# A change to a kernel

A Trainium2 kernel in raw Bass for eight cores. Each change is traced through the code before it is run; then its result is given, and at the end why.

## The inputs

From the reference program:

~~~python
kernel_name = 'mk_xattn_seq_d4_seqx_r4_e7bea6'
~~~

The reference program's inputs, by name, type and shape, before any split over the cores:

~~~text
x: float32 [8, 112, 256]
ctx_1024: float32 [8, 375, 256]
L0_xattn_sa_wq: float32 [256, 256]
L0_xattn_sa_bq: float32 [256]
L0_xattn_sa_wk: float32 [256, 256]
L0_xattn_sa_bk: float32 [256]
L0_xattn_sa_wv: float32 [256, 256]
L0_xattn_sa_bv: float32 [256]
L0_xattn_sa_wo: float32 [256, 256]
L0_xattn_sa_bo: float32 [256]
L0_xattn_ca_wq: float32 [256, 256]
L0_xattn_ca_bq: float32 [256]
L0_xattn_ca_wk: float32 [256, 256]
L0_xattn_ca_bk: float32 [256]
L0_xattn_ca_wv: float32 [256, 256]
L0_xattn_ca_bv: float32 [256]
L0_xattn_ca_wo: float32 [256, 256]
L0_xattn_ca_bo: float32 [256]
L0_xattn_ln1_g: float32 [256]
L0_xattn_ln1_b: float32 [256]
L0_xattn_ln2_g: float32 [256]
L0_xattn_ln2_b: float32 [256]
L0_xattn_ln3_g: float32 [256]
L0_xattn_ln3_b: float32 [256]
L0_xattn_router_w: float32 [256, 8]
L0_xattn_router_b: float32 [8]
L0_xattn_e_w1: float32 [8, 256, 1024]
L0_xattn_e_b1: float32 [8, 1024]
L0_xattn_e_w2: float32 [8, 1024, 256]
L0_xattn_e_b2: float32 [8, 256]
L1_xattn_ln1_g: float32 [256]
L1_xattn_ln1_b: float32 [256]
L1_xattn_ln2_g: float32 [256]
L1_xattn_ln2_b: float32 [256]
L1_xattn_ln3_g: float32 [256]
L1_xattn_ln3_b: float32 [256]
L1_xattn_a1_wq: float32 [256, 256]
L1_xattn_a1_wk: float32 [256, 256]
L1_xattn_a1_wv: float32 [256, 256]
L1_xattn_a1_wo: float32 [256, 256]
L1_xattn_a1_bo: float32 [256]
L1_xattn_a2_wq: float32 [256, 256]
L1_xattn_a2_wk: float32 [256, 256]
L1_xattn_a2_wv: float32 [256, 256]
L1_xattn_a2_wo: float32 [256, 256]
L1_xattn_a2_bo: float32 [256]
L1_xattn_ff_w1: float32 [256, 2048]
L1_xattn_ff_b1: float32 [2048]
L1_xattn_ff_w2: float32 [1024, 256]
L1_xattn_ff_b2: float32 [256]
L1_xattn_d_q1: float32 [1]
L1_xattn_d_k1: float32 [1]
L1_xattn_d_v1: float32 [1]
L1_xattn_d_w1: float32 [1]
L1_xattn_d_q2: float32 [1]
L1_xattn_d_k2: float32 [1]
L1_xattn_d_v2: float32 [1]
L1_xattn_d_w2: float32 [1]
L2_xattn_ln_g: float32 [256]
L2_xattn_ln_b: float32 [256]
L2_xattn_wq: float32 [256, 1024]
L2_xattn_bq: float32 [1024]
L2_xattn_wkv: float32 [256, 2048]
L2_xattn_bkv: float32 [2048]
L2_xattn_wo: float32 [1024, 256]
L2_xattn_bo: float32 [256]
L3_xattn_ln1_g: float32 [256]
L3_xattn_ln1_b: float32 [256]
L3_xattn_attn_qkv_w: float32 [768, 256]
L3_xattn_attn_qkv_b: float32 [768]
L3_xattn_attn_proj_w: float32 [256, 256]
L3_xattn_attn_proj_b: float32 [256]
L3_xattn_ln2_g: float32 [256]
L3_xattn_ln2_b: float32 [256]
L3_xattn_q_w: float32 [256, 256]
L3_xattn_q_b: float32 [256]
L3_xattn_k_w: float32 [256, 256]
L3_xattn_k_b: float32 [256]
L3_xattn_v_w: float32 [256, 256]
L3_xattn_v_b: float32 [256]
L3_xattn_ca_proj_w: float32 [256, 256]
L3_xattn_ca_proj_b: float32 [256]
L3_xattn_ln3_g: float32 [256]
L3_xattn_ln3_b: float32 [256]
L3_xattn_fc_w: float32 [1024, 256]
L3_xattn_fc_b: float32 [1024]
L3_xattn_proj_w: float32 [256, 1024]
L3_xattn_proj_b: float32 [256]
~~~

## The kernel

This version passes the check below. Parts that the changes do not touch are left out, as marked.

~~~python
import math
from contextlib import ExitStack
import concourse.bass as bass
from concourse import mybir
F32 = mybir.dt.float32
BF16 = mybir.dt.bfloat16
F16 = mybir.dt.float16
U32 = mybir.dt.uint32
ALU = mybir.AluOpType
ACT = mybir.ActivationFunctionType
AX = mybir.AxisListType
NCORES = 8
T, D, M = 112, 256, 375
H = 16
HD, HD2 = D // H, 64
HT = 8
KT = D // 128
C, MC = 3, M // 3
E, FF = 8, 1024
FT = FF // 128
NG, GM = 2, FT // 2
MAGIC = 1.5 * 2.0 ** 23
EPS = 1e-5
NRING = 4
NP = 5
NT = 3
SLOTS = 4
HOME = [0, 1, 2, 3, "ff", "attn", 0, 1]
SLOT = KT * FF + FT * D
COLS = {}
# ... lines 31 to 39 left out
    ("L1_xattn_d_q1", 1), ("L1_xattn_d_k1", 1), ("L1_xattn_d_v1", 1), ("L1_xattn_d_w1", 1),
    ("L1_xattn_d_q2", 1), ("L1_xattn_d_k2", 1), ("L1_xattn_d_v2", 1), ("L1_xattn_d_w2", 1),
    ("L0_xattn_ln1_g", 2), ("L0_xattn_ln1_b", 2), ("L0_xattn_ln2_g", 2), ("L0_xattn_ln2_b", 2),
    ("head_masks", 8), ("head_masks_scaled", 8), ("wide_masks_scaled", 2),
]:
    COLS[_name] = (sum(n for _, n in COLS.values()), _n)
NCOL = sum(n for _, n in COLS.values())
ROWS = {name: i for i, name in enumerate([
    "L0_xattn_sa_bo", "L0_xattn_ca_bo", "L0_xattn_ln1_g", "L0_xattn_ln1_b", "L0_xattn_ln2_g", "L0_xattn_ln2_b",
    "L0_xattn_ln3_g", "L0_xattn_ln3_b", "L1_xattn_a1_bo", "L1_xattn_a2_bo", "L1_xattn_ff_b2", "L2_xattn_bo",
    "L3_xattn_attn_proj_b", "L3_xattn_ca_proj_b", "L3_xattn_proj_b"])}
NROW = len(ROWS)
WEIGHTS = {
    "L0_xattn_sa_wq": (D, D, False), "L0_xattn_sa_wk": (D, D, False), "L0_xattn_sa_wv": (D, D, False),
    "L0_xattn_sa_wo": (D, D, False), "L0_xattn_ca_wq": (D, D, False), "L0_xattn_ca_wk": (D, D, False),
    "L0_xattn_ca_wv": (D, D, False), "L0_xattn_ca_wo": (D, D, False), "L0_xattn_router_w": (D, E, False),
    "L1_xattn_a1_wq": (D, D, False), "L1_xattn_a1_wk": (D, D, False), "L1_xattn_a1_wv": (D, D, False),
    "L1_xattn_a1_wo": (D, D, False), "L1_xattn_a2_wq": (D, D, False), "L1_xattn_a2_wk": (D, D, False),
    "L1_xattn_a2_wv": (D, D, False), "L1_xattn_a2_wo": (D, D, False), "L1_xattn_ff_w1": (D, 2 * FF, False),
    "L1_xattn_ff_w2": (FF, D, False), "L2_xattn_wq": (D, H * HD2, False), "L2_xattn_wkv": (D, 2 * H * HD2, False),
    "L2_xattn_wo": (H * HD2, D, False), "L3_xattn_attn_qkv_w": (D, 3 * D, True), "L3_xattn_attn_proj_w": (D, D, True),
    "L3_xattn_q_w": (D, D, True), "L3_xattn_k_w": (D, D, True), "L3_xattn_v_w": (D, D, True),
    "L3_xattn_ca_proj_w": (D, D, True), "L3_xattn_fc_w": (D, FF, True), "L3_xattn_proj_w": (FF, D, True)}
class Layer:
    def __init__(self, name, kind, pre=None, res=None, quant=None, causal=False, cross=False, replace=False, **w):
        self.name, self.kind, self.pre, self.res = name, kind, pre, res
        self.quant, self.causal, self.cross, self.replace, self.w = quant, causal, cross, replace, w
        self.wide = kind == "wide"
        self.hd = HD2 if self.wide else HD
        self.per = 1 if cross else 4
        self.slots = H // self.per
        self.keys = M if cross else T
        self.chunk, self.chunks = (MC, C) if cross else (T, 1)
        self.halves = 2
L0SA = Layer("L0sa", "attn", res="L0_xattn_sa_bo", causal=True,
             q=("L0_xattn_sa_wq", 0), k=("L0_xattn_sa_wk", 0), v=("L0_xattn_sa_wv", 0), o=("L0_xattn_sa_wo", 0),
             bq=("L0_xattn_sa_bq", 0), bk=("L0_xattn_sa_bk", 0), bv=("L0_xattn_sa_bv", 0))
L0CA = Layer("L0ca", "attn", pre=("L0_xattn_ln1_g", "L0_xattn_ln1_b"), replace=True, res="L0_xattn_ca_bo", cross=True,
             q=("L0_xattn_ca_wq", 0), k=("L0_xattn_ca_wk", 0), v=("L0_xattn_ca_wv", 0), o=("L0_xattn_ca_wo", 0),
             bq=("L0_xattn_ca_bq", 0), bk=("L0_xattn_ca_bk", 0), bv=("L0_xattn_ca_bv", 0))
ROUTE = Layer("route", "route", pre=("L0_xattn_ln2_g", "L0_xattn_ln2_b"), replace=True)
L0LN = Layer("L0ln", "norm", pre=("L0_xattn_ln3_g", "L0_xattn_ln3_b"))
L1A1 = Layer("L1a1", "attn", pre=("L1_xattn_ln1_g", "L1_xattn_ln1_b"), res="L1_xattn_a1_bo", quant=1,
             q=("L1_xattn_a1_wq", 0), k=("L1_xattn_a1_wk", 0), v=("L1_xattn_a1_wv", 0), o=("L1_xattn_a1_wo", 0))
L1A2 = Layer("L1a2", "attn", pre=("L1_xattn_ln2_g", "L1_xattn_ln2_b"), res="L1_xattn_a2_bo", quant=2, cross=True,
             q=("L1_xattn_a2_wq", 0), k=("L1_xattn_a2_wk", 0), v=("L1_xattn_a2_wv", 0), o=("L1_xattn_a2_wo", 0))
L1FF = Layer("L1ff", "geglu", pre=("L1_xattn_ln3_g", "L1_xattn_ln3_b"), res="L1_xattn_ff_b2",
             w1=("L1_xattn_ff_w1", 0), w2=("L1_xattn_ff_w2", 0), b1=("L1_xattn_ff_b1", 0))
L2AT = Layer("L2at", "wide", pre=("L2_xattn_ln_g", "L2_xattn_ln_b"), res="L2_xattn_bo", causal=True,
             q=("L2_xattn_wq", 0), k=("L2_xattn_wkv", 0), v=("L2_xattn_wkv", H * HD2), o=("L2_xattn_wo", 0),
             bq=("L2_xattn_bq", 0), bk=("L2_xattn_bkv", 0), bv=("L2_xattn_bkv", 8))
L3SA = Layer("L3sa", "attn", pre=("L3_xattn_ln1_g", "L3_xattn_ln1_b"), res="L3_xattn_attn_proj_b", causal=True,
             q=("L3_xattn_attn_qkv_w", 0), k=("L3_xattn_attn_qkv_w", D), v=("L3_xattn_attn_qkv_w", 2 * D),
             o=("L3_xattn_attn_proj_w", 0), bq=("L3_xattn_attn_qkv_b", 0), bk=("L3_xattn_attn_qkv_b", 2),
             bv=("L3_xattn_attn_qkv_b", 4))
L3CA = Layer("L3ca", "attn", pre=("L3_xattn_ln2_g", "L3_xattn_ln2_b"), res="L3_xattn_ca_proj_b", cross=True,
             q=("L3_xattn_q_w", 0), k=("L3_xattn_k_w", 0), v=("L3_xattn_v_w", 0), o=("L3_xattn_ca_proj_w", 0),
             bq=("L3_xattn_q_b", 0), bk=("L3_xattn_k_b", 0), bv=("L3_xattn_v_b", 0))
L3FF = Layer("L3ff", "gelu", pre=("L3_xattn_ln3_g", "L3_xattn_ln3_b"), res="L3_xattn_proj_b",
             w1=("L3_xattn_fc_w", 0), w2=("L3_xattn_proj_w", 0), b1=("L3_xattn_fc_b", 0))
OPEN = [L3SA, L3CA, L3FF]
LAYERS = [L0SA, L0CA, ROUTE, L0LN, L1A1, L1A2, L1FF, L2AT, L3SA, L3CA, L3FF]
BEFORE = {L.name: LAYERS[i - 1] for i, L in enumerate(LAYERS) if i}
SELF_ORDER = {
    "plain": "k0 q0 k1 s0 mx0 q1 s1 mx1 ex0 ex1 v s2 mx2 ve tp0 s3 mx3 rs0 te0 ex2 | tp1 av0 te1 ex3 | tp2 av1 te2 fin0 rs1 |"
             " tp3 av2 te3 tro0 | av3 |",
    "wide": "q0 q1 s0 mx0 q2 s1 mx1 ex0 q3 ex1 s2 mx2 tp0 s3 mx3 rs0 te0 ex2 | tp1 av0 te1 ex3 | tp2 av1 te2 fin0 rs1 |"
            " tp3 av2 te3 tro0 | av3 wh |",
    "quant": "k0 q0 v s0 mx0 s1 mx1 ve ex0 k1 q1 rc0 ex1 s2 mx2 sp0 rc1 s3 mx3 tp0 ex2 sp1 te0 | ex3 rc2 tp1 av0 sp2 te1 |"
             " rc3 tp2 av1 sp3 te2 fin0 | tp3 av2 te3 tro0 | av3 |",
}
def attention_steps(L, gap=(), after=(), fill=()):
    fill = list(fill)
    out = ([("ln", L)] if L.pre else []) + list(gap)
    if L in OPEN:
        out.append(("beat", L, 2))
    out += [("trx", L, 0), ("trx", L, 1), ("xb", L)]
    if L in OPEN:
        out.append(("beat", L, 2))
    out += list(after)
    if L.cross:
        out += [("q", L, 0), ("qm", L, 0, 0)]
        if L in OPEN:
            out.append(("beat", L, 5))
        later = {1: [("qm", L, 0, 1), ("q", L, 1)], 4: [("qm", L, 1, 0)], 6: [("qm", L, 1, 1)]}
        lags = ([("s", 0), ("mx", 1), ("ex", 2), ("rc", 3), ("sp", 4), ("tp", 5), ("te", 6), ("av", 7)] if L.quant else
                [("s", 0), ("mx", 1), ("ex", 2), ("tp", 3), ("te", 4), ("av", 5)])
        half = L.slots // L.halves
        for i in range(L.slots + lags[-1][1]):
            out += [(kind, L, i - lag) for kind, lag in lags if 0 <= i - lag < L.slots]
            out += later.get(i, [])
            n = i - lags[-1][1]
            if not L.quant and i in (half + 2, L.slots + 2):
                out.append(("rs", L, i // half - 1))
            if n == half:
                out.append(("fin", L, 0))
            if n == half + 1:
                out.append(("tro", L, 0))
            if n == half + 3:
                out.append(("wh", L))
            if fill:
                out += fill.pop(0)
    else:
        for part in SELF_ORDER["wide" if L.wide else "quant" if L.quant else "plain"].split("|"):
            for word in part.split():
                kind = word.rstrip("0123456789")
                out.append((kind, L) + ((int(word[len(kind):]),) if len(kind) < len(word) else ()))
            out += fill.pop(0) if fill else []
    out += [x for f in fill for x in f]
    last = [("fin", L, 1), ("tro", L, 1), ("wo", L)]
    if L in (L0CA, L3CA):
        last[2:2] = [("beat", L, 2)]
        last[0:0] = [("beat", L, 3)]
    return out + ([] if L.cross or L.wide else [("wh", L)]) + last
def hidden_steps(L, gap=(), after=(), fill=()):
    fill = list(fill)
    out = [("ln", L)] + list(gap)
    if L in OPEN:
        out.append(("beat", L, 9))
    out += [("trx", L, 0), ("trx", L, 1), ("xb", L)]
    if L in OPEN:
        out.append(("beat", L, 2))
    out += list(after)
    for m in range(FT + 2):
        if m < FT:
            out += [("fg", L, m), ("fa", L, m)] if L.kind == "geglu" else [("fa", L, m)]
        if m >= 2:
            out.append(("f2", L, m - 2))
        if fill:
            out += fill.pop(0)
    return out + [("fx", L)]
def expert_steps(fill):
    out, groups = [], [(e, g) for e in range(E) for g in range(NG)]
    for i in range(len(groups) + 1):
        if i < len(groups):
            out.append(("eh", None) + groups[i])
        if i >= 1:
            e, g = groups[i - 1]
            out.append(("ey", None, e, g))
            if g == NG - 1:
                out.append(("ew", None, e))
            if i == 1:
                out.append(("rtp", ROUTE))
            if e < E - 1:
                out.append(("ws", None, e + 1, g))
            if i == 1:
                out.append(("rtw", ROUTE))
        out += fill.get(i, [])
    return out
def context(L):
    keys = [[("kc", L, mt), ("kce", L, mt)] for mt in range(KT)]
    values = [[("vc", L, c), ("vce", L, c)] for c in range(C)]
    return keys, values
def network_steps():
    k0, v0 = context(L0CA)
    k1, v1 = context(L1A2)
    k3, v3 = context(L3CA)
    k2 = [[("k2", L2AT, mt), ("k2e", L2AT, mt)] for mt in range(8)]
    v2 = [[("v2", L2AT, h), ("v2e", L2AT, h)] for h in range(4)]
    out = attention_steps(L0SA, after=[("cols", None), ("tables", None)], fill=[k0[0], k0[1], v0[0]])
    out += attention_steps(L0CA, gap=[v0[1][0], v0[2][0]], after=[v0[1][1], v0[2][1]], fill=[[] for _ in range(17)] + [[("bt", ROUTE)]])
    out.insert(out.index(("wo", L0CA)), ("ws", None, 0, 0))
    out += [("tab", None, "gelu"), ("ln", ROUTE), ("beat", ROUTE, 9), ("trx", ROUTE, 0), ("trx", ROUTE, 1), ("beat", ROUTE, 2),
            ("xb", ROUTE), ("ws", None, 0, 1)]
    beside = {0: [("rt1", ROUTE)], 2: [("rt2", ROUTE)], 3: [("rt3", ROUTE), ("cl", L2AT)], 5: [("cln", L2AT)], 6: [("ctr", L2AT, 0)], 7: [("ctr", L2AT, 1)]}
# ... lines 205 to 211 left out
    out += attention_steps(L2AT, gap=k2[6] + k2[7] + [v3[0][0]], after=[v3[0][1]])
    out += attention_steps(L3SA, gap=[v3[1][0]], after=[v3[1][1]])
    out += attention_steps(L3CA, gap=[v3[2][0]], after=[v3[2][1]])
    out += [("tab", None, "gelu")]
    out += hidden_steps(L3FF)
    return out
RING = {"trx", "ctr", "q", "k", "v", "kc", "vc", "k2", "v2", "s", "tro", "wo", "fg", "fa", "eh", "bt", "rt1", "rt2", "rt3"}
EMPTIED_BY = {"v": "ve", "kc": "kce", "vc": "vce", "k2": "k2e", "v2": "v2e", "s": "ex"}
class Plan:
    def __init__(self):
        self.steps = network_steps()
        self.ring = self.order(lambda k, L: k in RING)
        self.slot = self.order(lambda k, L: k == "s")
        self.norm = self.order(lambda k, L: k in ("ln", "cl"))
        self.normed = self.order(lambda k, L: k == "ln")
# ... lines 227 to 229 left out
        self.raw_mask = self.order(lambda k, L: k == "k" and bool(L.quant))
        self.masked_q = self.order(lambda k, L: k == "qm")
        self.summed = self.order(lambda k, L: k == "rc")
        self.quant_max = self.order(lambda k, L: k == "mx" and bool(L.quant))
# ... lines 234 to 245 left out
    def order(self, wanted):
        out = {}
        for st in self.steps:
            if wanted(st[0], st[1]):
                out[self.key(st)] = len(out)
        return out
    @staticmethod
    def key(st):
        return (st[0], st[1].name if st[1] else "moe") + st[2:]
D_NAMES = ["L1_xattn_d_q1", "L1_xattn_d_k1", "L1_xattn_d_v1", "L1_xattn_d_w1",
           "L1_xattn_d_q2", "L1_xattn_d_k2", "L1_xattn_d_v2", "L1_xattn_d_w2"]
def network(nc, t, out):
    plan = Plan()
    steps, key_of = plan.steps, plan.key
    with ExitStack() as ctx:
        def sb(name, shape, dt=F32):
            return ctx.enter_context(nc.sbuf_tensor(name, shape, dt))
        def sem(name):
            return ctx.enter_context(nc.semaphore(name))
        def bank(name, dt=F32):
            return ctx.enter_context(nc.psum_tensor(name, [128, 512 if dt == F32 else 1024], dt))
# ... lines 267 to 274 left out
        magic_masked = sb("magic_masked", [128, HT])
        neghalf = sb("neghalf", [128, 1])
        wide_bias = sb("wide_bias", [128, 8, 2])
        touched = sb("touched", [128, 1])
        def col(name, i=0, n=1):
            return cols[:, COLS[name][0] + i:COLS[name][0] + i + n]
        def row(name):
            return rows[:, ROWS[name], :]
# ... lines 283 to 289 left out
        def span(buf, at, k, n):
            return buf[:, at:at + k * n].rearrange("p (k n) -> p k n", k=k)
# ... lines 292 to 304 left out
        LATE = [(2, L1_ATTN), (3, ["L2_xattn_wkv"]), ("ff", ["L1_xattn_ff_w1", "L1_xattn_ff_w2"]),
# ... lines 306 to 318 left out
        cT, ctok, cnT = sb("cT", [128, KT, M]), sb("ctok", [T, D]), sb("cnT", [128, KT, T])
        stats, mv, nrm = sb("stats", [T, 2, 6]), sb("mv", [T, 2, 2]), sb("nrm", [T, 2, 2])
        qT = sb("qT", [128, 8, T])
        qS = sb("q_split", [128, KT, 2, T], F16)
# ... lines 323 to 334 left out
        P = sb("P", [128, NP, 4 * T])
        w2_low = sb("w2_low", [128, FT * D], F16)
        PT = sb("P_turned", [128, NT, 2 * 4 * T + 16], F16)
        PTI = PT[:].bitcast(BF16)
# ... lines 339 to 341 left out
        OT = sb("OT", [128, 8, T])
# ... lines 343 to 358 left out
        TP = [bank(f"turned{i}") for i in range(2)]
        O = [bank(f"attn_out{i}") for i in range(2)]
        Y = O
        s = {n: sem(n) for n in [
            "ident_in", "cols_in", "half_in", "x_in", "ctx_in", "ctok_in", "rows_in", "route_in", "tables_done", "rows_done", "pad_done",
            "ring_full", "xb_done", "pool_chain", "dve_chain", "act_chain", "stat_done", "rstd_done", "xn_done", "ctok_normed",
            "part_done", "clipped", "int_done", "int_act", "q_masked", "max_done", "rq_done", "rc_done", "whole_max", "scaled_dve",
            "scaled_act", "tp_done", "tp_hi", "turned", "av_done",
            "inverse_done", "fin_done", "y_full", "y_free", "hid_split", "w2_high", "w2_split", "b1_high", "b1_split", "gate_full", "rt_max", "rt_exp", "rt_gap", "rt_w", "comb_done", "stored"]}
        ring_free = [sem(f"ring_free{i}") for i in range(NRING)]
        def ring_bank(key):
            return ring[plan.ring[key] % NRING]
        def ring_mark(key):
            return ring_free[plan.ring[key] % NRING]
        def wait_full(eng, key):
            eng.wait_ge(s["ring_full"], plan.ring[key] + 1)
        def wait_emptied(eng, key):
            u = plan.ring[key]
            eng.wait_ge(ring_free[u % NRING], u // NRING + 1)
        def wait_bank(eng, key):
            u = plan.ring[key]
            if u >= NRING:
                eng.wait_ge(ring_free[u % NRING], u // NRING)
        def wait_x(eng, L):
            if L is L0SA:
                eng.wait_ge(s["x_in"], 16)
            elif L is L0LN:
                eng.wait_ge(s["y_free"], plan.y["ew", "moe", E - 1] + 1)
            else:
                B = BEFORE[L.name]
                if B is L0LN:
                    eng.wait_ge(s["xn_done"], plan.normed["ln", B.name] + 1)
                elif "o" in B.w:
                    wait_emptied(eng, ("wo", B.name))
                else:
                    eng.wait_ge(s["y_free"], plan.y["fx", B.name] + 1)
        def wait_hT(eng, L, kind="trx"):
            for kt in range(KT):
                wait_emptied(eng, (kind, L.name, kt))
        def wait_weight(eng, w):
            eng.wait_ge(w_in[w[0]], 16)
        def wait_turned(eng, j):
            eng.wait_ge(s["turned"], j + 1)
        def wait_scaled(eng, L, n):
            for by, count in plan.scaled[L.name, n].items():
                eng.wait_ge(s["scaled_" + by], count)
        def wtile(w, kt, c0, n):
            return weight[w[0]][:, kt, w[1] + c0:w[1] + c0 + n]
        def parity(L):
            return LAYERS.index(L) % 2
        by_slot = {j: k for k, j in plan.slot.items()}
        def slot_before(j, back):
            return by_slot[j - back]
        layer_of = {L.name: L for L in LAYERS}
        def inv_delta(L, which):
            i = 4 * (L.quant - 1) + "qkvw".index(which)
            return dinv[:, i:i + 1]
        def raw_slot(key):
            return plan.int[key] % 2
        def wait_raw(eng, key):
            eng.wait_ge(s["int_done"], plan.int[key] - 1)
            done = sum(before[0] == "k" and v < plan.int[key] - 1 for before, v in plan.int.items())
            if done:
                eng.wait_ge(s["int_act"], done)
        def quant_source(st):
            kind, L = st[0], st[1]
            ringkey = ({"ve": "v", "kce": "kc", "vce": "vc"}.get(kind, kind), L.name) + st[2:]
            p, n = {"q": (128, T), "k": (128, T), "ve": (T, D), "kce": (128, M), "vce": (MC, D)}[kind]
            return ringkey, p, n, kind[0]
        def scores_in(L, n):
            return L.per * L.keys
        def load(eng, name):
            eng.dma_start(weight[name], t[name].rearrange("(k p) n -> p k n", p=128)).then_inc(w_in[name], 16)
        def load_expert(sp, e):
            for name, place in zip(("L0_xattn_e_w1", "L0_xattn_e_w2"), expert[e]):
                sp.dma_start(place, t[name][e].rearrange("(k p) n -> p k n", p=128)).then_inc(expert_in[e], 16)
        with nc.Block() as block:
# ... lines 436 to 478 left out
            def _(pe):
                pe.wait_ge(s["ident_in"], 16)
                for st in steps:
                    kind, L, a, key = st[0], st[1], st[2:], key_of(st)
                    if kind in RING:
                        wait_bank(pe, key)
                        to = ring_bank(key)
                    if kind == "beat":
                        for i in range(a[0]):
                            pe.matmul(TP[0][0:T, 0:4 * T], ident16[0:T, 0:T], causal16[:], start=True, stop=True)
# ... lines 489 to 532 left out
                    elif kind == "s":
# ... lines 534 to 536 left out
                        if L.cross and h8 % 4 == 0:
                            pe.wait_ge(s["q_masked"], plan.masked_q["qm", L.name, mt, h8 // 4] + 1)
                        if n == 0 or (not L.wide and h8 == 0):
                            if L.quant:
# ... lines 541 to 555 left out
                        if L.wide:
                            wait_emptied(pe, ("q", L.name, n))
                        if L is L0SA and n == 0:
                            pe.wait_ge(s["half_in"], 16 * 2)
                            pe.wait_ge(s["pad_done"], 1)
# ... lines 561 to 577 left out
                    elif kind == "tp":
                        n, = a
                        j = plan.slot["s", L.name, n]
                        if j >= 2:
                            wait_turned(pe, j - 2)
# ... lines 583 to 591 left out
                    elif kind == "av":
                        n, = a
                        j = plan.slot["s", L.name, n]
                        half = n // (L.slots // L.halves)
                        if n == 0:
# ... lines 597 to 695 left out
            def _(act):
                for name in (L0_ATTN[1], L0_ATTN[0]):
                    load(act, name)
                act.wait_ge(s["pad_done"], 1)
                act.activation(touched[:], neghalf[:], ACT.Exp)
                for st in steps:
                    kind, L, a, key = st[0], st[1], st[2:], key_of(st)
# ... lines 703 to 760 left out
                    elif kind == "ex":
                        n, = a
                        j = plan.slot["s", L.name, n]
                        frm = ring_bank(("s", L.name, n))
                        act.wait_ge(s["max_done"], j + 1)
# ... lines 766 to 774 left out
                    elif kind == "sp" and L.quant and "act" in plan.scaled[L.name, a[0]]:
                        n, = a
                        j = plan.slot["s", L.name, n]
                        act.wait_ge(s["rq_done"], plan.summed["rc", L.name, n] + 1)
                        for i in ([0] if L.cross else [2, 3]):
# ... lines 780 to 783 left out
                    elif kind == "te" and not L.quant:
                        n, = a
                        j = plan.slot["s", L.name, n]
                        w = L.per * L.chunks * T
                        act.wait_ge(s["tp_done"], j + 1)
# ... lines 789 to 793 left out
                        wait_full(act, key)
                        if m >= 2:
                            wait_emptied(act, ("fa", L.name, m - 2))
                        act.activation(gate[:, m % 2, :], frm[:, 0:T], ACT.Gelu, bias=col(L.w["b1"][0], FT + m)
                                       ).then_inc(ring_mark(key), 1)
                    elif kind == "fa" and L.kind == "gelu":
                        m, = a
                        wait_full(act, key)
                        act.activation(hid[:, 0, m, :], frm[:, 0:T], ACT.Gelu, bias=col(L.w["b1"][0], m)).then_inc(ring_mark(key), 1)
                    elif kind == "eh":
                        e, g = a
                        wait_full(act, key)
                        if e * NG + g >= 2:
                            act.wait_ge(s["hid_split"], e * NG + g - 1)
                        act.activation(gates[g].rearrange("p m n -> p (m n)"), frm[:, 0:GM * T], ACT.Gelu).then_inc(ring_mark(key), 1)
                    elif kind == "ws":
                        e, g = a
                        ms = slice(g * GM, (g + 1) * GM)
                        act.wait_ge(expert_in[e], 32)
                        if e >= 2:
                            act.wait_ge(s["y_full"], plan.y["ew", "moe", e - 2] + 1)
                        act.activation(w2_halves[e % 2][0][:, ms, :], expert[e][1][:, ms, :], ACT.Copy).then_inc(s["w2_high"], 1)
                    elif kind == "bt":
                        wait_full(act, key)
                        act.activation(b1_parts[:], frm[:, 0:128], ACT.Copy).then_inc(s["b1_high"], 1)
                    elif kind == "tab":
                        act.activation(touched[:], neghalf[:], ACT.Gelu if a[0] == "gelu" else ACT.Exp)
                    elif kind == "rt2":
                        wait_full(act, key)
                        act.activation(cbT, frm[0:E, 0:T], ACT.Copy).then_inc(ring_mark(key), 1)
            @block.gpsimd
            def _(pool):
                chain = [0]
                def link(ins):
                    chain[0] += 1
                    ins.then_inc(s["pool_chain"], 1)
                    pool.wait_ge(s["pool_chain"], chain[0])
                pool.wait_ge(s["rows_in"], 16)
                link(pool.tensor_tensor(row("L0_xattn_ln1_b"), row("L0_xattn_ln1_b"), row("L0_xattn_ca_bo"), ALU.add))
                pool.wait_ge(s["pad_done"], 1)
                for st in steps:
                    kind, L, a, key = st[0], st[1], st[2:], key_of(st)
                    if kind == "cols":
                        pool.wait_ge(s["cols_in"], 16)
                    elif kind == "tables":
                        pool.wait_ge(s["tables_done"], 1)
                    elif kind == "xb" and L.replace:
                        pool.wait_ge(s["xn_done"], plan.normed["ln", L.name] + 1)
                        link(pool.tensor_tensor(xb[:], xn[:], row(L.pre[0]), ALU.mult))
                        pool.tensor_tensor(xb[:], xb[:], row(L.pre[1]), ALU.add).then_inc(s["xb_done"], 1)
                    elif kind == "xb":
                        if L.pre:
                            pool.wait_ge(s["xn_done"], plan.normed["ln", L.name] + 1)
                        else:
                            wait_x(pool, L)
                        pool.tensor_tensor(xb[:], x[:], row(L.res), ALU.add).then_inc(s["xb_done"], 1)
                    elif kind in ("ln", "cl"):
                        i = plan.norm[key]
                        pool.wait_ge(s["stat_done"], i + 1)
                        slot = kind == "cl"
                        pool.tensor_tensor(nrm[:, slot, 1:2], nrm[:, slot, 0:1], neghalf[0:T, :], ALU.pow).then_inc(s["rstd_done"], 1)
                    elif kind == "mx" and L.quant:
                        n, = a
                        j = plan.slot["s", L.name, n]
                        pool.wait_ge(s["whole_max"], plan.quant_max[key] + 1)
                        if j >= 4:
                            wait_emptied(pool, slot_before(j, 4))
                        pool.tensor_scalar(negm[:, j % 4, 0:L.per], negmax[:, j % 4, 0:L.per],
                                           dmul[0:T, 2 * (L.quant - 1):2 * L.quant - 1], None, ALU.mult).then_inc(s["max_done"], 1)
                    elif kind == "rt1":
                        pool.wait_ge(s["rt_max"], 1)
                        pool.tensor_tensor(ex[:], euler[:], lg[:], ALU.pow).then_inc(s["rt_exp"], 1)
                    elif kind == "rtp":
                        pool.wait_ge(s["rt_gap"], 1)
                        pool.tensor_tensor(rt[:, 4:5], euler[:, 0:1], rt[:, 3:4], ALU.pow).then_inc(s["rt_w"], 1)
                    elif kind == "rc":
                        n, = a
                        j = plan.slot["s", L.name, n]
                        pool.wait_ge(s["rc_done"], plan.summed[key] + 1)
                        if plan.summed[key] >= 4:
                            before = slot_before(j, 4)
                            wait_scaled(pool, layer_of[before[1]], before[2])
                        pool.tensor_scalar(rq[:, j % 4, 0:L.per], rsum[:, j % 4, 0:L.per], inv_delta(L, "w")[0:T], None, ALU.mult
                                           ).then_inc(s["rq_done"], 1)
            @block.vector
            def _(dve):
                chain = [0]
                def link(ins):
                    chain[0] += 1
                    ins.then_inc(s["dve_chain"], 1)
                    dve.wait_ge(s["dve_chain"], chain[0])
                dve.memset(neghalf[:], -0.5)
                dve.memset(euler[:], math.e)
                dve.memset(PT[:], 0.0).then_inc(s["pad_done"], 1)
                for st in steps:
                    kind, L, a, key = st[0], st[1], st[2:], key_of(st)
                    if kind in RING and kind not in EMPTIED_BY:
                        frm = ring_bank(key)
                    if kind == "cols":
                        dve.wait_ge(s["cols_in"], 16)
                    elif kind == "tables":
                        d0 = COLS["L1_xattn_d_q1"][0]
                        dve.reciprocal(dinv[:], cols[:, d0:d0 + 8])
                        for i in range(2):
                            dve.tensor_scalar(dmul[:, 2 * i:2 * i + 1], col(D_NAMES[4 * i]), col(D_NAMES[4 * i + 1]), HD ** -0.5,
                                              ALU.mult, ALU.mult)
                            dve.tensor_scalar(dmul[:, 2 * i + 1:2 * i + 2], col(D_NAMES[4 * i + 2]), col(D_NAMES[4 * i + 3]), None, ALU.mult)
                        at = COLS[L2AT.w["bk"][0]][0] + L2AT.w["bk"][1]
                        dve.tensor_tensor(wide_bias[:], cols[:, at:at + 8].unsqueeze(2).to_broadcast([128, 8, 2]),
                                          wide_masks.unsqueeze(1).to_broadcast([128, 8, 2]), ALU.mult)
                        dve.tensor_scalar(magic_masked[:], masks, -MAGIC, None, ALU.mult).then_inc(s["tables_done"], 1)
                    elif kind in ("ln", "cl"):
                        i, slot = plan.norm[key], kind == "cl"
                        src, dst = (ctok, ctok) if slot else (x, xn)
                        if slot:
                            dve.wait_ge(s["ctok_in"], 16)
                        else:
                            wait_x(dve, L)
                        link(dve.bn_stats(stats[:, slot, :], src[:]))
                        link(dve.bn_aggr(mv[:, slot, :], stats[:, slot, :]))
                        r = nrm[:, slot, :]
                        dve.tensor_scalar(r[:, 0:1], mv[:, slot, 1:2], EPS, None, ALU.add).then_inc(s["stat_done"], 1)
                        if slot:
                            continue
                        if L is L0LN:
                            dve.wait_ge(s["rows_in"], 16)
                            link(dve.scalar_tensor_tensor(xn[:], src[:], mv[:, slot, 0:1], row(L.pre[0]), ALU.subtract, ALU.mult))
                        dve.wait_ge(s["rstd_done"], i + 1)
                        if L is L0LN:
                            dve.scalar_tensor_tensor(x[:], xn[:], r[:, 1:2], row(L.pre[1]), ALU.mult, ALU.add).then_inc(s["xn_done"], 1)
                        else:
                            dve.tensor_scalar(dst[:], src[:], mv[:, slot, 0:1], r[:, 1:2], ALU.subtract, ALU.mult
                                              ).then_inc(s["xn_done"], 1)
                    elif kind == "cln":
                        i = plan.norm["cl", L.name]
                        dve.wait_ge(s["rstd_done"], i + 1)
                        dve.tensor_scalar(ctok[:], ctok[:], mv[:, 1, 0:1], nrm[:, 1, 1:2], ALU.subtract, ALU.mult
                                          ).then_inc(s["ctok_normed"], 1)
                    elif kind in ("trx", "ctr"):
                        kt, = a
                        wait_full(dve, key)
                        dst = (cnT if kind == "ctr" else hT)[:, kt, :]
                        if L.pre:
                            ins = dve.tensor_scalar(dst, frm[:, 0:T], col(L.pre[0], kt), col(L.pre[1], kt), ALU.mult, ALU.add)
                        else:
                            ins = dve.tensor_copy(dst, frm[:, 0:T])
                        ins.then_inc(ring_mark(key), 1)
                    elif kind in ("q", "k", "ve", "kce", "vce") and L.quant:
                        ringkey, p, n, which = quant_source(st)
                        r = raw[0:p, raw_slot(key), 0:n]
                        if kind in ("q", "k"):
                            wait_full(dve, ringkey)
                            if plan.int[key] >= 2:
                                wait_raw(dve, key)
                            dve.tensor_scalar(r, ring_bank(ringkey)[0:p, 0:n], inv_delta(L, which)[0:p], MAGIC, ALU.mult, ALU.add
                                              ).then_inc(ring_mark(ringkey), 1)
                        wait_emptied(dve, ringkey)
                        dve.tensor_scalar(r, r, MAGIC - 128.0, MAGIC + 127.0, ALU.max, ALU.min).then_inc(s["clipped"], 1)
                        dve.wait_ge(s["clipped"], plan.int[key] + 1)
                        if kind == "q":
                            ins = dve.tensor_scalar(qI[:, a[0], :], r, MAGIC, None, ALU.subtract)
                        elif kind == "ve":
                            ins = dve.tensor_scalar(vSI[:], r, MAGIC, None, ALU.subtract)
                        elif kind == "vce":
                            ins = dve.tensor_scalar(vCI[:, a[0], :], r, MAGIC, None, ALU.subtract)
                        elif kind == "kce":
                            ins = dve.tensor_scalar(kTI[:, a[0], :], r, MAGIC, None, ALU.subtract)
                        else:
                            ins = dve.scalar_tensor_tensor(kSI[:, a[0] * HT:a[0] * HT + 6, :], r.unsqueeze(1).to_broadcast([128, 6, n]),
                                                           MAGIC, masks[:, 0:6].unsqueeze(2).to_broadcast([128, 6, n]),
                                                           ALU.subtract, ALU.mult)
                        ins.then_inc(s["int_done"], 1)
                    elif kind == "q" and L.cross:
                        mt, = a
                        dve.wait_ge(s["part_done"], plan.part[key] + 1)
                        dve.scalar_tensor_tensor(qS[:, mt, 1, :], frm[:, 0:T], col(L.w["bq"][0], L.w["bq"][1] + mt), qS[:, mt, 0, :],
                                                 ALU.add, ALU.subtract).then_inc(ring_mark(key), 1)
                    elif kind == "qm":
                        mt, part = a
                        if L.quant:
                            dve.wait_ge(s["int_done"], plan.int["q", L.name, mt] + 1)
                        else:
# ... lines 976 to 982 left out
                    elif kind == "q" and L.wide:
# ... lines 984 to 986 left out
                        dve.tensor_tensor(qT[:, 2 * n:2 * n + 2, :], frm[:, 0:2 * T].rearrange("p (k n) -> p k n", k=2),
                                          bias.unsqueeze(2).to_broadcast([128, 2, T]), ALU.add).then_inc(ring_mark(key), 1)
                    elif kind == "q" and a[0] == 1:
                        mt, = a
                        wait_full(dve, key)
                        dve.tensor_scalar(qT[:, mt, :], frm[:, 0:T], col(L.w["bq"][0], L.w["bq"][1] + mt), None, ALU.add
                                          ).then_inc(ring_mark(key), 1)
                    elif kind == "k":
                        mt, = a
                        wait_full(dve, key)
                        dve.scalar_tensor_tensor(kS[:, mt * HT:(mt + 1) * HT, :], frm[:, 0:T].unsqueeze(1).to_broadcast([128, HT, T]),
                                                 col(L.w["bk"][0], L.w["bk"][1] + mt),
                                                 masks_scaled.unsqueeze(2).to_broadcast([128, HT, T]),
                                                 ALU.add, ALU.mult).then_inc(ring_mark(key), 1)
                    elif kind in ("ve", "vce", "v2e"):
                        dve.wait_ge(s["part_done"], plan.part[key] + 1)
# ... lines 1003 to 1012 left out
                    elif kind == "kce":
                        mt, = a
                        dve.wait_ge(s["part_done"], plan.part[key] + 1)
                        dve.scalar_tensor_tensor(kT[:, 1, mt, :], ring_bank(("kc", L.name, mt))[:, 0:M],
                                                 col(L.w["bk"][0], L.w["bk"][1] + mt), kT[:, 0, mt, :], ALU.add, ALU.subtract
                                                 ).then_inc(ring_mark(("kc", L.name, mt)), 1)
                    elif kind == "mx":
                        n, = a
                        scores = ("s", L.name, n)
                        j = plan.slot[scores]
                        wait_full(dve, scores)
                        if j >= 4:
# ... lines 1025 to 1032 left out
                    elif kind == "rc":
                        n, = a
                        j = plan.slot["s", L.name, n]
                        wait_emptied(dve, ("s", L.name, n))
                        if plan.summed[key] >= 4:
                            dve.wait_ge(s["rq_done"], plan.summed[key] - 3)
                        dve.reciprocal(rsum[:, j % 4, 0:L.per], sums[:, parity(L), n * L.per:(n + 1) * L.per]).then_inc(s["rc_done"], 1)
                    elif kind == "sp" and L.quant and "dve" in plan.scaled[L.name, a[0]]:
                        n, = a
                        j = plan.slot["s", L.name, n]
                        dve.wait_ge(s["rq_done"], plan.summed["rc", L.name, n] + 1)
                        for i in range(2):
                            cs = slice(i * L.keys, (i + 1) * L.keys)
                            last = dve.tensor_scalar(P[0:T, j % NP, cs], P[0:T, j % NP, cs], rq[:, j % 4, i:i + 1], MAGIC,
                                                     ALU.mult, ALU.add)
                        last.then_inc(s["scaled_dve"], 1)
                    elif kind == "te":
                        n, = a
                        j = plan.slot["s", L.name, n]
                        w = L.per * L.chunks * T
                        src = TP[j % 2][0:L.chunk, 0:w]
# ... lines 1054 to 1067 left out
                    elif kind == "fin":
# ... lines 1069 to 1072 left out
                        src = O[half][0:T, 0:w]
                        last_slot = plan.slot["s", L.name, (half + 1) * (L.slots // L.halves) - 1]
                        if L.quant:
                            dve.wait_ge(s["av_done"], last_slot + 1)
# ... lines 1077 to 1085 left out
                    elif kind == "tro":
# ... lines 1087 to 1091 left out
                        if "bv" in L.w:
                            bias = col(L.w["bv"][0], L.w["bv"][1] + half * nk, nk)
                            if nk == 1:
                                ins = dve.tensor_scalar(OT[:, half, :], frm[:, 0:T], bias, None, ALU.add)
                            else:
                                ins = dve.tensor_tensor(dst, src, bias.unsqueeze(2).to_broadcast([128, nk, T]), ALU.add)
                        else:
                            ins = dve.tensor_copy(dst, src)
                        ins.then_inc(ring_mark(key), 1)
                    elif kind == "wo":
                        wait_full(dve, key)
                        dve.wait_ge(s["xb_done"], plan.xb["xb", L.name] + 1)
                        dve.tensor_tensor(x[:], frm[0:T, 0:D], xb[:], ALU.add).then_inc(ring_mark(key), 1)
                    elif kind == "fx":
                        dve.wait_ge(s["y_full"], plan.y[key] + 1)
                        dve.wait_ge(s["xb_done"], plan.xb["xb", L.name] + 1)
                        dve.tensor_tensor(x[:], Y[0][0:T, 0:D], xb[:], ALU.add).then_inc(s["y_free"], 1)
                    elif kind == "fa" and L.kind == "geglu":
                        m, = a
                        wait_full(dve, key)
                        wait_emptied(dve, ("fg", L.name, m))
                        dve.scalar_tensor_tensor(hid[:, 0, m, :], frm[:, 0:T], col(L.w["b1"][0], m), gate[:, m % 2, :],
                                                 ALU.add, ALU.mult).then_inc(ring_mark(key), 1)
                    elif kind == "ws":
                        e, g = a
# ... lines 1117 to 1120 left out
                    elif kind == "bt":
                        dve.wait_ge(s["b1_high"], 1)
                        dve.wait_ge(s["route_in"], 96)
                        dve.tensor_tensor(b1_parts[64:128, :], frm[64:128, 0:128], b1_parts[64:128, :], ALU.subtract
                                          ).then_inc(ring_mark(key), 1)
                        dve.tensor_tensor(tile_rows[:], identh[:, 0:64], identh[:, 64:128], ALU.add).then_inc(s["b1_split"], 1)
                    elif kind == "eh":
                        e, g = a
# ... lines 1129 to 1132 left out
                        high, low = hidS[:, e % 2, ms, 0:T], hidS[:, e % 2, ms, T:2 * T]
                        link(dve.tensor_copy(high, gates[g]))
                        dve.tensor_tensor(low, gates[g], high, ALU.subtract).then_inc(s["hid_split"], 1)
                    elif kind == "ew":
# ... lines 1137 to 1141 left out
                        else:
                            dve.wait_ge(s["y_free"], plan.y[key])
                            if e == 1:
                                wait_emptied(dve, ("rt3", ROUTE.name))
                        dve.scalar_tensor_tensor(x[:], Y[e % 2][0:T, 0:D], comb[:, e:e + 1], x[:] if e else xb[:], ALU.mult, ALU.add
                                                 ).then_inc(s["y_free"], 1)
                    elif kind == "rt1":
                        r = rt
                        wait_full(dve, key)
                        dve.wait_ge(s["route_in"], 96)
                        dve.tensor_tensor(lg[:], frm[0:T, 0:E], rb_row[:], ALU.add).then_inc(ring_mark(key), 1)
                        wait_emptied(dve, key)
                        link(dve.tensor_reduce(r[:, 0:1], lg[:], AX.X, ALU.max, negate=True))
                        dve.tensor_scalar(lg[:], lg[:], r[:, 0:1], None, ALU.add).then_inc(s["rt_max"], 1)
                    elif kind == "rtp":
                        r = rt
                        dve.wait_ge(s["rt_exp"], 1)
                        link(dve.tensor_reduce(r[:, 1:2], ex[:], AX.X, ALU.add))
                        link(dve.reciprocal(r[:, 2:3], r[:, 1:2]))
                        link(dve.tensor_scalar(pr[:], ex[:], r[:, 2:3], None, ALU.mult))
                        link(dve.max(top[:], pr[:]))
                        link(dve.max_index(topi[:], top[:], pr[:]))
                        dve.tensor_tensor(r[:, 3:4], top[:, 1:2], top[:, 0:1], ALU.subtract).then_inc(s["rt_gap"], 1)
                        dve.tensor_copy(topf[:], topi[:])
                    elif kind == "rtw":
                        r = rt
                        dve.wait_ge(s["rt_w"], 1)
                        link(dve.tensor_scalar(r[:, 5:6], r[:, 4:5], 1.0, None, ALU.add))
                        link(dve.reciprocal(r[:, 6:7], r[:, 5:6]))
                        link(dve.tensor_tensor(r[:, 7:8], r[:, 6:7], r[:, 4:5], ALU.mult))
                        dve.tensor_scalar(c1[:], iota[:], topf[:, 0:1], r[:, 6:7], ALU.is_equal, ALU.mult)
                        link(dve.tensor_scalar(c2[:], iota[:], topf[:, 1:2], r[:, 7:8], ALU.is_equal, ALU.mult))
                        dve.tensor_tensor(comb[:], c1[:], c2[:], ALU.add).then_inc(s["comb_done"], 1)
                    elif kind == "rt3":
                        wait_full(dve, key)
                        dve.wait_ge(s["y_free"], plan.y["ew", "moe", 0] + 1)
                        dve.tensor_tensor(x[:], frm[0:T, 0:D], x[:], ALU.add).then_inc(ring_mark(key), 1)
_NAMES = ["L0_xattn_e_w1", "L0_xattn_e_w2", "L0_xattn_e_b2", "L0_xattn_router_b"]
def kernel(**inputs):
# ... lines 1181 to 1192 left out
    arrays["causal16"] = _np.tile(_np.where(_np.tri(T) > 0, 0.0, -1e30), (1, 4)).astype(bf16)
    arrays["iota"] = _np.tile(_np.arange(E, dtype=_np.float32), (T, 1))
# ... lines 1195 to 1199 left out
    for name, (_, n) in COLS.items():
        if name in made:
            parts.append(made[name])
        elif n == 1:
            parts.append(_np.broadcast_to(given[name].reshape(1, 1), (128, 1)))
        else:
            parts.append(given[name].reshape(n, 128).T)
    arrays["cols"] = _np.concatenate(parts, axis=1)
    arrays["rows"] = _np.stack([given[name] for name in ROWS])
# ... lines 1209 to 1211 left out
    for name, a in list(arrays.items()) + list(per_core.items()):
        shared = None if name in per_core else _np.ascontiguousarray(a)
        for c in range(NCORES):
            feeds[c][f"in_{name}_dram"] = _np.ascontiguousarray(a[c]) if shared is None else shared
        one = feeds[0][f"in_{name}_dram"]
        aps[name] = nc.dram_tensor(f"in_{name}_dram", one.shape, mybir.dt.from_np(one.dtype), kind="ExternalInput").ap()
    out = nc.dram_tensor("out_dram", (T, D), F32, kind="ExternalOutput").ap()
# ... lines 1219 to 1222 left out
~~~

## The check

Each version is built for the chip and then run in the instruction-level simulator with its race detector on. The run must end, and the outputs must be finite and agree with the reference within bounds. A version can fail by a data race, a semaphore race, a deadlock, NaN or inf, wrong values, a read of memory that it has not written, or a refusal by the build. The simulator fills memory that was never written with NaN and refuses most reads of bytes that still belong to an earlier tile. The race detector takes semaphore waits and drains, with what follows from them, as order. Queue order serves between TensorE's matmuls and transposes, except in the row-tile case below; on another engine it does not order a compute instruction's write after an earlier compute instruction's read, whatever the distance. It also counts as data races, when nothing orders them, two engines on one PSUM bank and 32-partition quadrant, reads included; two matmuls from different row tiles of one tiling mode into one bank and quadrant; and two Pool instructions in which different Q7 cores both read or both write the same 16 partitions, the cores being counted from each operand's start partition. A wait on an engine's compute instruction covers its earlier compute instructions. Most reads of SBUF or PSUM bytes last written under another tensor's name are refused, padding included.

## Change 1, to the kernel above

~~~diff
--- before.py
+++ after.py
@@ -851,7 +851,8 @@
                         i = plan.norm[key]
                         pool.wait_ge(s["stat_done"], i + 1)
                         slot = kind == "cl"
-                        pool.tensor_tensor(nrm[:, slot, 1:2], nrm[:, slot, 0:1], neghalf[0:T, :], ALU.pow).then_inc(s["rstd_done"], 1)
+                        pool.scalar_tensor_tensor(nrm[:, slot, 1:2], mv[:, slot, 1:2], EPS, neghalf[0:T, :], ALU.add, ALU.pow
+                                                  ).then_inc(s["rstd_done"], 1)
                     elif kind == "mx" and L.quant:
                         n, = a
                         j = plan.slot["s", L.name, n]
@@ -910,9 +911,8 @@
                         else:
                             wait_x(dve, L)
                         link(dve.bn_stats(stats[:, slot, :], src[:]))
-                        link(dve.bn_aggr(mv[:, slot, :], stats[:, slot, :]))
+                        dve.bn_aggr(mv[:, slot, :], stats[:, slot, :]).then_inc(s["stat_done"], 1)
                         r = nrm[:, slot, :]
-                        dve.tensor_scalar(r[:, 0:1], mv[:, slot, 1:2], EPS, None, ALU.add).then_inc(s["stat_done"], 1)
                         if slot:
                             continue
                         if L is L0LN:
~~~

### Trace

1. The diff has two hunks.
 - Hunk 1, Pool, kinds "ln" and "cl": a `tensor_tensor` pow over `nrm[:, slot, 0:1]` becomes `scalar_tensor_tensor` reading `mv[:, slot, 1:2]`, immediate EPS and `neghalf[0:T, :]`, writing `nrm[:, slot, 1:2]`; it still increments `rstd_done`.
 - Hunk 2, Vector, same kinds: `bn_aggr` loses `link` (its `dve_chain` increment and the wait) and now increments `stat_done`. The `tensor_scalar` that wrote `nrm[:, slot, 0:1]` is removed.

2. Pool operands. `mv` and `nrm` are `[T, 2, 2]`, so each slice is `[112, 1]`; `neghalf[0:T, :]` is `[112, 1]`. All are fp32 in SBUF starting at partition 0, and none is in PSUM. The arithmetic is (var + EPS) pow -0.5, the same as before. The Trainium skill does not say whether Pool takes this instruction form. Pow on Pool was already in use through `tensor_tensor`, and nothing printed shows a refusal. A small risk stays open.

3. Are the bytes Pool reads ordered after their writer? Pool runs `pool.wait_ge(s["stat_done"], i + 1)`. Each "ln" or "cl" step gives exactly one increment, now from `bn_aggr` itself. At i = 0 Pool waits for 1, at i = 5 for 6, and the last norm waits for its index plus one. The increment fires when `bn_aggr` completes, so `mv[:, slot, 1:2]` is in place. `neghalf` is covered by `pool.wait_ge(s["pad_done"], 1)`. `nrm[:, slot, 0:1]` now has no writer and, in the printed code, no reader: `r` is used only as `r[:, 1:2]`, and `cln` uses `nrm[:, 1, 1:2]`.

4. Can a later write to `mv` overtake Pool's new read? In slot 0, Vector waits `rstd_done` >= i + 1 before its last instruction of the step, so Pool's read is finished before the next `bn_aggr` on slot 0. Slot 1 is used by "cl", which appears in the printed lines once, for L2AT. `cln` waits `rstd_done` before reading `mv[:, 1, 0:1]`. `stats` is rewritten by the next `bn_stats`, and that too comes after an `rstd_done` wait, which implies that the previous `bn_aggr` ended. Closed by `dve.wait_ge(s["rstd_done"], i + 1)`.

5. Removed wait: `link` made Vector wait for `bn_aggr` before going on. `chain[0]` is counted in Python, so the remaining links still wait for matching values: after one norm the count rises by 1 instead of 2, and nothing hangs. What in each branch relied on the lost wait?
 - "cl": `continue` follows; the later `cln` is covered by `rstd_done`.
 - Ordinary "ln", for example L0CA: the next Vector instruction is the `tensor_scalar` after `dve.wait_ge(s["rstd_done"], i + 1)`. That covers `bn_aggr` transitively: `bn_aggr` → `stat_done` → Pool → `rstd_done`. Its read of `mv[:, slot, 0:1]` is ordered.

6. L0LN takes another path. After `bn_aggr(...).then_inc(s["stat_done"], 1)` the lines are `dve.wait_ge(s["rows_in"], 16)` and `link(dve.scalar_tensor_tensor(xn[:], src[:], mv[:, slot, 0:1], row(L.pre[0]), ALU.subtract, ALU.mult))`. Is there a wait on `bn_aggr` between? `rows_in` counts a DMA of the rows table and says nothing of Vector's progress. The `rstd_done` wait comes only after this instruction. The wait inside this `link` also comes after the instruction it wraps. The preceding link, on `bn_stats`, covers `bn_stats` but not the later `bn_aggr`. So the write of `mv[:, 0, 0:2]` and the read of `mv[:, 0, 0:1]` are separated by queue order alone.

7. Does Vector's queue order suffice? The Trainium skill's page "VectorE: DVE Perf Modes" says that the drain between operations does not protect a same-engine read after write, and that a `[P, 1]` statistic consumed as the next instruction's scalar operand was measured stale everywhere. That is this exact shape, with the removed `tensor_scalar` no longer between the two. The check likewise takes waits and drains as order, with queue order between compute instructions serving only TensorE's matmuls and transposes, except in the row-tile case. The race exists on every schedule, since no semaphore wait separates the two.

8. Remaining places. `dve.scalar_tensor_tensor(x[:], xn[:], r[:, 1:2], ...)` for L0LN follows both the link and the `rstd_done` wait. `x` as source is ordered by `wait_x` on the last "ew" `y_free`. No PSUM bank changes, and no semaphore gains a second producer.

9. Weighing. The certain fault is the unordered read of L0LN's mean straight after `bn_aggr`. A build refusal of Pool's new instruction form would come earlier, but no printed line supports it. Deadlock and semaphore counts close. The forecast is a data race on `mv` in the L0LN norm step.

Verdict before the run: it fails with a data race (chance of passing: 5 in 100).

### Result

The version was refused by the build.

~~~text
ValueError: I-3142: Engine Pool is invalid for TensorScalarPtr instruction. Must be DVE. A scalar_tensor_tensor runs only on the Vector engine (DVE), and the compiler refuses the program. Use nc.vector.scalar_tensor_tensor
  line 1219, in kernel: network(nc, aps, out)
  line 824, in network: @block.gpsimd
  line 854, in _: pool.scalar_tensor_tensor(nrm[:, slot, 1:2], mv[:, slot, 1:2], EPS, neghalf[0:T, :], ALU.add, ALU.pow
~~~

## Trying a fix

The message names Pool and a `scalar_tensor_tensor`, called TensorScalarPtr, which only the Vector engine takes. Line 854 is the call that change 1 put into the "ln"/"cl" branch; 824 and 1219 are its callers. Step 2 had left this open. No other printed Pool line uses that form. The repair keeps the EPS addition on Pool, fed by `bn_aggr`, in accepted instructions: a `tensor_scalar` add into `nrm[:, slot, 0:1]`, then the former `tensor_tensor` pow. The second reads what the first writes, so `link` must stand between. The refusal also hid the race of step 6: L0LN reads `mv[:, slot, 0:1]` with no wait after `bn_aggr`. Vector can wait there for `stat_done` at `i + 1`, which leaves the other norms without the removed wait.

~~~diff
--- before.py
+++ after.py
@@ -852,6 +852,6 @@
                         pool.wait_ge(s["stat_done"], i + 1)
                         slot = kind == "cl"
-                        pool.scalar_tensor_tensor(nrm[:, slot, 1:2], mv[:, slot, 1:2], EPS, neghalf[0:T, :], ALU.add, ALU.pow
-                                                  ).then_inc(s["rstd_done"], 1)
+                        link(pool.tensor_scalar(nrm[:, slot, 0:1], mv[:, slot, 1:2], EPS, None, ALU.add))
+                        pool.tensor_tensor(nrm[:, slot, 1:2], nrm[:, slot, 0:1], neghalf[0:T, :], ALU.pow).then_inc(s["rstd_done"], 1)
                     elif kind == "mx" and L.quant:
                         n, = a
@@ -918,4 +918,5 @@
                         if L is L0LN:
                             dve.wait_ge(s["rows_in"], 16)
+                            dve.wait_ge(s["stat_done"], i + 1)
                             link(dve.scalar_tensor_tensor(xn[:], src[:], mv[:, slot, 0:1], row(L.pre[0]), ALU.subtract, ALU.mult))
                         dve.wait_ge(s["rstd_done"], i + 1)
~~~

Pool already runs `tensor_scalar` and the `tensor_tensor` pow, so the refusal should go. `link` counts one more `pool_chain` increment per norm and waits for exactly it. In L0LN the wait for `stat_done` at `i + 1` is met by its own `bn_aggr`, so the mean is ordered and nothing deadlocks. Rewrites of `nrm` and `mv` stay behind `rstd_done`. The remaining risk is a left-out line that used `pool_chain` or relied on the removed wait; it weighs little. Chance of passing: 92 in 100.

The patched version passed the check.

The run confirms that Pool takes both instructions, and the check found no race or hang in the patched version; it was not run on a chip. The patch cures the refusal and keeps the EPS addition on Pool. It gives up the single fused instruction: each norm has one more Pool instruction and a wait between the two. The added `stat_done` wait was not tested alone, so its need rests on steps 6 and 7.

## Why change 1 failed

The deciding rule comes from the message: the engine decides whether an instruction form is legal, and this form exists for the Vector engine alone. Shapes, memory, the pow operation and semaphore counts play no part. Before the change these lines were safe because Pool ran pow through `tensor_tensor` and Vector added EPS. The refusal comes before any simulation, so that run examined no race or value.

On a chip. The build refuses this version, so no program exists and nothing reaches a chip.

The trace in hindsight. Step 2 had the right place and left it: "nothing printed shows a refusal. A small risk stays open." The printed code gave a hint: the other printed `scalar_tensor_tensor` calls are issued as `dve.`, while the printed Pool work uses only `tensor_tensor` and `tensor_scalar`. That pattern is no proof, but the message supplies the rule. Step 9 rightly said that a refusal would come before a race, then ranked it below. Step 5 says that the count rises by 1 instead of 2 after one norm. That is false for L0LN, which keeps the `link` on its `scalar_tensor_tensor`: there it rises by 2 instead of 3. The waits still match.

Steps 6 and 7 found an L0LN read of `mv[:, slot, 0:1]` after `bn_aggr` with no wait between. No run showed this race, but it follows from the printed lines and the check's rule; the patched version puts a `stat_done` wait there. Step 7's "exact shape" overstates: the Trainium skill's measurement of a stale statistic used `tensor_reduce`, not `bn_aggr`.

To carry over. When a change gives an engine a different instruction form, as here with `tensor_tensor` becoming `scalar_tensor_tensor` on Pool, check that this form is allowed on that engine before tracing any order. The ALU operation being accepted there in another form does not settle it.
